# A change to a kernel

A Trainium2 kernel in raw Bass. Each change is traced through the code before it is run; then its result is given, and at the end why.

## The inputs

From the reference program:

~~~python
kernel_name = 'mk_conv_attn_hybrid_d2_conv_nchw128_r4_519542'
~~~

The reference program's inputs, by name, type and shape:

~~~text
x: float32 [8, 32, 16, 16]
L0_conv_offset_w: float32 [18, 32, 3, 3]
L0_conv_offset_b: float32 [18]
L0_conv_weight: float32 [32, 32, 3, 3]
L0_conv_bias: float32 [32]
L1_attn_W_in: float32 [32, 128]
L1_attn_W_delta: float32 [64, 64]
L1_attn_W_B: float32 [64, 64]
L1_attn_W_C: float32 [64, 64]
L1_attn_W_out: float32 [64, 32]
L1_attn_A: float32 [64, 64]
L1_attn_D: float32 [64]
L1_ffn_ffn_w1: float32 [33, 19, 32, 128]
L1_ffn_ffn_b1: float32 [33, 19, 128]
L1_ffn_ffn_w2: float32 [33, 19, 128, 32]
L1_ffn_ffn_b2: float32 [33, 19, 32]
L1_ffn_wq: float32 [33, 19, 32, 32]
L1_ffn_wk: float32 [33, 19, 32, 32]
L1_ffn_wv: float32 [33, 19, 32, 32]
L1_ffn_wo: float32 [33, 19, 32, 32]
L1_ffn_attn_mask: bool [33, 19]
L1_ffn_ffn_mask: bool [33, 19]
~~~

## The kernel

This version passes the check below. Parts that the changes do not touch are left out, as marked.

~~~python
from contextlib import ExitStack
import concourse.bass as bass
from concourse import mybir
B, C, HW = 8, 32, 256
SIDE = 16
PAIRS, HALVES = 4, 2
TAPS = 9
OFFS = 2 * TAPS
DI = 64
LAYERS, OPS, HID = 33, 19, 128
TOK = HALVES * HW
SEQ = PAIRS * HW
GN_EPS = 1e-5
BANK = 512
GROUPS, PER = 4, 16
def columns(sizes):
    at, out = 0, {}
    for name, size in sizes:
        out[name] = (at, at + size)
        at += size
    return out, at
CONST, CONST_W = columns([("offset_b", 1), ("conv_b", 1), ("level", SIDE), ("ident", 128),
                          ("centre", 128), ("pairs", PAIRS), ("onehot", HALVES * (2 * PER - 1)), ("grid", TOK)])
SSM, SSM_W = columns([("w_xs", PAIRS * DI), ("w_delta", 128), ("w_b", 128), ("w_c", 128),
                      ("w_gate", PAIRS * HALVES * 128), ("w_out", HALVES * C), ("a", DI)])
def hybrid_kernel(nc, x, const, offset_w, conv_w, ssm_w, spread_w, masks, steps, w_attn, w_up, w_down, out):
    f32, bf16, i32, u32, u8 = (mybir.dt.float32, mybir.dt.bfloat16, mybir.dt.int32, mybir.dt.uint32, mybir.dt.uint8)
    ALU = mybir.AluOpType
    ACT = mybir.ActivationFunctionType
    AX = mybir.AxisListType
    SCALE = 1.0 / C ** 0.5
    ctx = ExitStack()
    with ctx:
        def sb(name, shape, dt=f32):
            return ctx.enter_context(nc.sbuf_tensor(name, shape, dt))
        def sem(name):
            return ctx.enter_context(nc.semaphore(name))
# ... lines 38 to 51 left out
        t2 = sb("t2", [128, TOK])
# ... lines 53 to 59 left out
        fin = sb("fin", [128, TOK])
# ... lines 61 to 69 left out
        def region(phase, n):
            a = used[phase]
            used[phase] = a + n
            assert used[phase] <= 31 * 1024
            return pool[:, a:a + n]
        PADDED = SIDE + 2
        HATS = 8 * 6 * SIDE
# ... lines 77 to 95 left out
        wat = region("ffn", 128)
        wup = region("ffn", HID + 4)[:, 0:HID + 1]
        wdn = region("ffn", C + 4)[:, 0:C + 1]
# ... lines 99 to 105 left out
        hid = region("ffn", PAIRS * TOK).rearrange("p (q n) -> p q n", q=PAIRS)
# ... lines 107 to 111 left out
        tab = sb("tab", [1, OPS * 3 * LAYERS])
        cand = sb("cand", [1, 3 * LAYERS])
        best = sb("best", [1, 4])
        cur = sb("cur", [1, 1])
        ctl = sb("ctl", [1, 4], i32)
        first_hid = sb("first_hid", [128, 1])
        ps = ctx.enter_context(nc.psum_tensor("ps", [128, 8 * BANK], f32))
        def bank(i, n=1):
            return ps[:, i * BANK:(i + n) * BANK]
        SLOTS = 3
        def on_pool(e):
            return e % GROUPS == GROUPS - 1 and e < DI - 1
        def on_dve_upto(e):
            return sum(not on_pool(i) for i in range(e + 1))
        def slot(e):
            return bank(2 + 2 * ((e + 2) % SLOTS), 2)
# ... lines 128 to 153 left out
        eps_set = sem("eps_set")
        late_scanned, late_prod_ready = sem("late_scanned"), sem("late_prod_ready")
        h_ready, row_done, ctl_step, ctl_words, ctl_ready, ctl_read, held = map(
            sem, ["h_ready", "row_done", "ctl_step", "ctl_words", "ctl_ready", "ctl_read", "held"])
        w_attn_in, w_up_in, w_down_in = sem("w_attn_in"), sem("w_up_in"), sem("w_down_in")
        bd_ready, qkv_done, qv_ready, k_ready, score_done, max_ready, exp_done, probT_done, probT_ready = map(
            sem, ["bd_ready", "qkv_done", "qv_ready", "k_ready", "score_done", "max_ready", "exp_done", "probT_done",
                  "probT_ready"])
        pv_done, ri_wide_ready, ri_turn_done, ri_turned_ready, head_ready, attn_out, attn_step = map(
            sem, ["pv_done", "ri_wide_ready", "ri_turn_done", "ri_turned_ready", "head_ready", "attn_out", "attn_step"])
        relu_table, exp_table = sem("relu_table"), sem("exp_table")
        up_done, act_relu, down_done, step_over = map(sem, ["up_done", "act_relu", "down_done", "step_over"])
        first_up_done, first_relu = sem("first_up_done"), sem("first_relu")
        fin_ready = [sem(f"fin_ready{half}") for half in range(HALVES)]
        out_stored = sem("out_stored")
        block = ctx.enter_context(nc.Block())
        ROWS = 3
        def sampling_chunk(eng, it, j):
            eng.wait_ge(hat_ready, it + 1)
            if it:
                eng.wait_ge(samp_turned, 6 * (it - 1) + 2 * j + 2)
            now = hat[:, it, :, 2 * j:2 * j + 2, :]
            eng.tensor_tensor(samp[j].rearrange("p c (y x) -> p c y x", y=SIDE),
                              now[:, :, 0, :].unsqueeze(3).broadcast_to([128, 8, SIDE, SIDE]),
                              now[:, :, 1, :].unsqueeze(2).broadcast_to([128, 8, SIDE, SIDE]),
                              ALU.mult).then_inc(samp_made[j], 1)
        def column_half(c):
            return slice(c * BANK, (c + 1) * BANK)
        def turn_bank(q):
            return 4 if q == PAIRS - 1 else 2
        def hold(eng, semaphore, value):
            eng.wait_ge(semaphore, value)
            eng.sem_inc(held, 1)
        def load_control(eng, regs):
            eng.load(regs, ctl[0:1, 0:4])
            eng.sem_inc(ctl_read, 1)
        def store(eng, half):
            eng.dma_start(out[half], fin[:, half * HW:(half + 1) * HW]).then_inc(out_stored, 16)
        def control_registers(eng, tag):
            return [eng.alloc_register(f"{tag}_{n}") for n in ("layer", "op", "attn", "ffn")]
        def counters(eng, tag):
            regs = [eng.alloc_register(f"{tag}_{n}") for n in ("steps", "attns", "ffns")]
            for r in regs:
                eng.reg_mov(r, 0)
            return regs
        @block.sync
        def _(sp):
            for half in range(HALVES):
                sp.dma_start(xq[:, half * HW:(half + 1) * HW], x[half]).then_inc(x_in, 16)
            sp.dma_start(offw[:, :], offset_w).then_inc(offw_in, 16)
            sp.dma_start(cst[:, :], const).then_inc(const_in, 16)
            sp.dma_start(convw[:, :], conv_w).then_inc(convw_in, 16)
            sp.dma_start(ssmw[:, :], ssm_w).then_inc(ssmw_in, 16)
            sp.dma_start(spread[:, :], spread_w).then_inc(spread_in, 16)
            sp.dma_start(mask8[:, :], masks).then_inc(ctl_in, 16)
            sp.dma_start(stepno[:, :], steps).then_inc(ctl_in, 16)
            for p, groups in ((0, (0, 1)), (1, (0, 1)), (2, (0, 1)), (0, (2,)), (1, (2,)), (2, (2,)),
                              (0, (3,)), (1, (3,)), (2, (3,))):
                sp.wait_ge(part_ready[p], 2)
                for g in groups:
                    sp.dma_start(stack[32 * p:32 * p + 32, g * SEQ:(g + 1) * SEQ],
                                 pieces[p][32 * g:32 * g + 32, :]).then_inc(stack_in[g], 16)
            regs = control_registers(sp, "sp")
            steps_done, _, _ = counters(sp, "sp")
            layer, op = regs[0], regs[1]
            sp.wait_ge(ctl_ready, 1)
            load_control(sp, regs)
            with sp.While(lambda: sp.snap(layer) < LAYERS):
                with sp.If(sp.snap(steps_done) > 0):
                    hold(sp, step_over, sp.snap(steps_done))
                sp.reg_add(steps_done, steps_done, 1)
                at = sp.snap(sp.snap(layer) * OPS + sp.snap(op), min_val=0, max_val=LAYERS * OPS - 1)
                sp.dma_start(wup, w_up[bass.ds(at, 1), :, :].rearrange("o c n -> (o c) n").unsqueeze(0)
                             .broadcast_to([PAIRS, C, HID + 1])).then_inc(w_up_in, 16)
                sp.dma_start(wdn, w_down[bass.ds(at, 1), :, :].rearrange("o c n -> (o c) n")).then_inc(w_down_in, 16)
                hold(sp, w_up_in, sp.snap(steps_done) * 16)
                hold(sp, w_down_in, sp.snap(steps_done) * 16)
                hold(sp, ctl_ready, sp.snap(steps_done) + 1)
                load_control(sp, regs)
            sp.wait_ge(fin_ready[0], 1)
            store(sp, 0)
            sp.wait_ge(out_stored, 16 * HALVES)
        @block.gpsimd
        def _(pool_e):
            pool_e.memset(ones[:, :], 1.0).then_inc(table_input, 1)
            pool_e.memset(eps[:, :], GN_EPS).then_inc(eps_set, 1)
            pool_e.memset(zero_bf[:, :], 0.0).then_inc(zero_set, 1)
            pool_e.memset(xpad, 0.0).then_inc(pad_zeroed, 1)
            pool_e.memset(wbd[:, :, :], 0.0).then_inc(wbd_zeroed, 1)
            pool_e.wait_ge(spread_in, 16)
            pool_e.tensor_copy(picks[:, :].rearrange("p (j b d) -> p b j d", j=PER, b=HALVES),
                               spread[:, :].rearrange("p (b j) -> p b j", b=HALVES).unsqueeze(3)
                               .broadcast_to([96, HALVES, PER, DI])).then_inc(picks_ready, 1)
            pool_e.wait_ge(const_in, 16)
            onehot = part["onehot"].rearrange("p (b w) -> p b w", b=HALVES)
            pool_e.tensor_copy(chosen[:, 0:2 * PER - 1], onehot[:, 0, :]).then_inc(chosen_ready, 1)
            pool_e.tensor_copy(chosen[:, 2 * PER - 1:], onehot[:, 1, PER - 1:]).then_inc(chosen_ready, 1)
            pool_e.tensor_copy(row0_picks[:, :].rearrange("p (k d) -> p k d", k=GROUPS * HALVES),
                               ident.rearrange("p (k j) -> p k j", j=PER)[:, :, 0].unsqueeze(2)
                               .broadcast_to([128, GROUPS * HALVES, DI])).then_inc(row0_picks_ready, 1)
            for it in range(HALVES * ROWS):
                sampling_chunk(pool_e, it, 2)
            pool_e.wait_ge(c_ready, 1)
            def product(e):
                j, g = divmod(e, GROUPS)
                if j >= 2:
                    pool_e.wait_ge(prod_summed, j - 1)
                pool_e.wait_ge(scanned, e + 1)
                return prod[GROUPS * (j % 2) + g], state[e % GROUPS]
            def added(j):
                e = GROUPS * j + GROUPS - 1
                pool_e.wait_ge(delta_copied, j + 1)
                if j:
                    pool_e.wait_ge(scanned, e - GROUPS + 1)
                pool_e.tensor_tensor(dbx[e % GROUPS], bx, delta_wide[j % 2], ALU.mult).then_inc(pool_dbx_ready, 1)
            pool_e.wait_ge(bx_ready, 1)
            for e in range(DI - 2):
                j, g = divmod(e, GROUPS)
                to, of = product(e)
                pool_e.tensor_tensor(to, of, cn, ALU.mult).then_inc(prod_ready, 1)
                if g == 0 and j < PER - 1:
                    added(j)
            to, of = product(DI - 2)
            for c in range(2):
                pool_e.tensor_tensor(to[:, column_half(c)], of[:, column_half(c)], cn[:, column_half(c)],
                                     ALU.mult).then_inc(late_prod_ready, 1)
        @block.scalar
        def _(act):
            def bring_in(function, n):
                act.activation(unused[:, 0:1], ones[:, :], function).then_inc(act_step, 1)
                act.wait_ge(act_step, n)
# ... lines 285 to 287 left out
            act.wait_ge(gn_var, 2)
            act.activation(gsd[:, :], mv[:, :, 1], ACT.Sqrt, bias=eps[:, :]).then_inc(gn_sd, 1)
            def evacuate_filters(n):
                half, side = divmod(n, 2)
                for two in range(2):
                    act.wait_ge(z_done, 2 * n + two + 1)
                    act.activation(zs[:, half, 2 * two:2 * two + 2, side, :], bank(3 + 2 * two, 2)
                                   .rearrange("p (q k) -> p q k", q=2)[:, :, 0:TAPS * C], ACT.Copy).then_inc(z_ready, 1)
            def hats(i):
                act.wait_ge(hat_abs, i + 1)
                v = hat[:, i, :, :, :].rearrange("p c o y -> p (c o y)")
                act.activation(v, v, ACT.Relu, bias=1.0, scale=-1.0).then_inc(hat_ready, 1)
            evacuate_filters(0)
            evacuate_filters(1)
# ... lines 302 to 316 left out
            def layer_norm(n):
                act.wait_ge(ln_cen, n + 1)
                act.activation(sq[:, :], bank(1), ACT.Square).then_inc(ln_sq, 1)
                act.wait_ge(ln_var, n + 1)
                act.activation(root[:, :], bank(2)[:, 0:16], ACT.Sqrt, bias=eps[:, :]).then_inc(ln_sd, 1)
            layer_norm(0)
            act.wait_ge(xs_done, 1)
# ... lines 324 to 334 left out
            def copy_delta(e):
                j = e // GROUPS
                act.wait_ge(delta_spread, e + 1)
                if j >= 2:
                    act.wait_ge(pool_dbx_ready, j - 1)
                act.activation(delta_wide[j % 2], slot(e), ACT.Copy).then_inc(delta_copied, 1)
            for e in range(DI):
# ... lines 342 to 345 left out
                if on_pool(e):
                    act.wait_ge(delta_copied, j + 1)
                else:
                    act.wait_ge(dbx_ready, on_dve_upto(e))
                act.activation(decay[:, :, 1:HW], decay[:, :, 1:HW], ACT.Exp,
                               scale=wt["a"][:, PER * g + j:PER * g + j + 1]).then_inc(da_ready, 1)
                act.activation(decay[:, :, 0], zero_bf[:, 0:PAIRS], ACT.Copy).then_inc(da_ready, 1)
            act.wait_ge(gate_in_done, 1)
            act.activation(gate, slot(DI - 3), ACT.Silu).then_inc(gate_ready, 1)
            bring_in(ACT.Sqrt, 3)
            layer_norm(1)
            regs = control_registers(act, "act")
            steps_done, attns, ffns = counters(act, "act")
            act.wait_ge(ctl_ready, 1)
            load_control(act, regs)
            with act.While(lambda: act.snap(regs[0]) < LAYERS):
                act.reg_add(steps_done, steps_done, 1)
                with act.If(act.snap(regs[2]) > 0):
                    a = act.snap(attns)
                    at = act.snap(act.snap(regs[0]) * OPS + act.snap(regs[1]), min_val=0, max_val=LAYERS * OPS - 1)
                    act.dma_start(wat, w_attn[bass.ds(at, 1), :, :].rearrange("o c n -> (o c) n").unsqueeze(0)
                                  .broadcast_to([PAIRS, C, 128])).then_inc(w_attn_in, 16)
                    act.activation(unused[:, 1:2], ones[:, :], ACT.Exp).then_inc(exp_table, 1)
                    act.wait_ge(exp_table, a + 1)
                    act.wait_ge(qkv_done, 3 * a + 1)
                    act.activation(qs, bank(0), ACT.Copy).then_inc(qv_ready, 1)
                    act.wait_ge(qkv_done, 3 * a + 3)
                    act.activation(vs, bank(2), ACT.Copy).then_inc(qv_ready, 1)
                    for q in range(PAIRS):
                        act.wait_ge(max_ready, PAIRS * a + q + 1)
                        if q >= 2:
                            act.wait_ge(probT_done, PAIRS * a + q - 1)
                        for c in range(4):
                            i = 4 * q + c
                            act.activation(es[q % 2][:, c, :], bank(4 + 2 * (q % 2), 2)[:, c * HW:(c + 1) * HW],
                                           ACT.Exp, bias=nm[:, i:i + 1], scale=SCALE,
                                           accum_out=sm[:, i:i + 1]).then_inc(exp_done, 1)
                    act.wait_ge(ri_turn_done, a + 1)
                    act.activation(ri_turned, bank(1), ACT.Copy).then_inc(ri_turned_ready, 1)
                    act.reg_add(attns, attns, 1)
                with act.If(act.snap(regs[3]) > 0):
                    f = act.snap(ffns)
                    act.activation(unused[:, 2:3], ones[:, :], ACT.Relu).then_inc(relu_table, 1)
                    act.wait_ge(relu_table, f + 1)
                    act.wait_ge(w_down_in, act.snap(steps_done) * 16)
                    for q in range(PAIRS):
                        act.wait_ge(up_done, PAIRS * f + q + 1)
                        act.activation(hid[:, q, :], bank(4 + q), ACT.Relu, bias=wdn[:, C:C + 1]).then_inc(act_relu, 1)
                    act.wait_ge(down_done, f + 1)
                    act.activation(h[:, :], bank(0), ACT.Identity, bias=wup[:, HID:HID + 1]).then_inc(h_ready, 1)
                    act.reg_add(ffns, ffns, 1)
                hold(act, h_ready, 1 + act.snap(attns) + act.snap(ffns))
                act.sem_inc(step_over, 1)
                hold(act, ctl_ready, act.snap(steps_done) + 1)
                load_control(act, regs)
            act.wait_ge(fin_ready[1], 1)
            store(act, 1)
        @block.vector
        def _(dve):
            made = [0]
            def step(ins):
                ins.then_inc(dve_step, 1)
                made[0] += 1
            def settle():
                dve.wait_ge(dve_step, made[0])
            dve.wait_ge(x_in, 16 * HALVES)
            for half in range(HALVES):
                step(dve.bn_stats(stats[:, half, :], xq[:, half * HW:(half + 1) * HW]))
# ... lines 414 to 430 left out
            dve.wait_ge(const_in, 16)
            dve.scalar_tensor_tensor(off, bank(2), part["offset_b"], part["grid"], ALU.add, ALU.add)\
               .then_inc(off_ready, 1)
            def distances(i):
                kk, half = divmod(i, HALVES)
                pos = bank(1)[:, half * HW:(half + 1) * HW].rearrange("p (c o) -> p c o", c=8)[:, :, 6 * kk:6 * kk + 6]
                v = hat[:, i, :, :, :]
                dve.tensor_tensor(v, pos.unsqueeze(3).broadcast_to([128, 8, 6, SIDE]),
                                  part["level"].unsqueeze(1).unsqueeze(1).broadcast_to([128, 8, 6, SIDE]),
                                  ALU.subtract).then_inc(hat_diff, 1)
                dve.wait_ge(hat_diff, i + 1)
                flat = v.rearrange("p c o y -> p (c o y)")
                dve.scalar_tensor_tensor(flat, flat, -1.0, flat, ALU.mult, ALU.max).then_inc(hat_abs, 1)
            dve.wait_ge(offT_done, 1)
            for half in range(HALVES):
# ... lines 446 to 451 left out
            dve.wait_ge(conv_done, 1)
            dve.tensor_scalar(t1[:, :], bank(0), part["conv_b"], None, ALU.add).then_inc(ln_in, 1)
            def layer_norm(n, dst):
                dve.wait_ge(ln_sq, n + 1)
                step(dve.tensor_copy(cen[:, :], bank(1)))
                dve.wait_ge(ln_sd, n + 1)
                step(dve.reciprocal(inv[:, :], root[:, :]))
                settle()
                dve.tensor_copy(inv_wide[:, :].rearrange("p (k c) -> p k c", k=16),
                                inv[:, :].unsqueeze(2).broadcast_to([128, 16, C])).then_inc(ln_inv, 1)
                dve.wait_ge(ln_turned, n + 1)
                return dve.tensor_tensor(dst[:, :], cen[:, :], bank(2), ALU.mult)
# ... lines 464 to 486 left out
            def added(e):
                dve.wait_ge(delta_spread, e + 1)
                if e >= GROUPS:
                    dve.wait_ge(scanned, e - GROUPS + 1)
                dve.tensor_tensor(dbx[e % GROUPS], bx, slot(e), ALU.mult).then_inc(dbx_ready, 1)
            def scan(e):
                if on_pool(e):
                    dve.wait_ge(pool_dbx_ready, e // GROUPS + 1)
                else:
                    dve.wait_ge(dbx_ready, on_dve_upto(e))
                dve.wait_ge(da_ready, 2 * e + 2)
                if e >= GROUPS:
                    dve.wait_ge(prod_ready, e - GROUPS + 1)
                dve.tensor_tensor_scan(state[e % GROUPS], slot(e), dbx[e % GROUPS], 0.0, ALU.mult, ALU.add)\
                   .then_inc(scanned, 1)
            added(0)
# ... lines 503 to 509 left out
            for c in range(2):
                dve.tensor_tensor_scan(state[-1][:, column_half(c)], slot(DI - 1)[:, column_half(c)],
                                       dbx[-1][:, column_half(c)], 0.0, ALU.mult, ALU.add).then_inc(late_scanned, 1)
                dve.wait_ge(late_scanned, c + 1)
                dve.wait_ge(prod_summed, PER - 2)
# ... lines 515 to 522 left out
            for half in range(HALVES):
                ins = dve.tensor_tensor(t2[:, half * HW:(half + 1) * HW], t1[:, half * HW:(half + 1) * HW],
                                        bank(2)[:, half * HW:(half + 1) * HW], ALU.add)
                if half:
                    ins.then_inc(ln_in, 1)
                else:
                    step(ins)
            settle()
            layer_norm(1, h).then_inc(h_ready, 1)
            regs = control_registers(dve, "dve")
            steps_done, attns, ffns = counters(dve, "dve")
            op_reg = dve.alloc_register("dve_chosen")
            def next_step(n):
                hold(dve, row_done, n + 1)
                c = 6 * n
                row = bank(3)[0:1, 0:OPS]
                dve.max(top[:, :], row).then_inc(ctl_step, 1)
                hold(dve, ctl_step, c + 1)
                dve.max_index(idx[:, :], top[:, :], row).then_inc(ctl_step, 1)
                hold(dve, ctl_step, c + 2)
                dve.load([op_reg], idx[0:1, 0:1])
                op = dve.snap(op_reg, min_val=0, max_val=OPS - 1)
                v = cand[:, :].rearrange("p (s l) -> p s l", s=3)
                dve.scalar_tensor_tensor(v, stepno[:, 0:LAYERS].unsqueeze(1).broadcast_to([1, 3, LAYERS]), cur[:, 0:1],
                                         tab[:, bass.ds(op * (3 * LAYERS), 3 * LAYERS)]
                                         .rearrange("p (s l) -> p s l", s=3), ALU.is_gt, ALU.mult).then_inc(ctl_step, 1)
                dve.wait_ge(ctl_step, c + 3)
                dve.tensor_reduce(best[:, 0:3], v, AX.X, ALU.max).then_inc(ctl_step, 1)
                dve.wait_ge(ctl_step, c + 4)
                dve.tensor_scalar(cur[:, :], best[:, 0:1], -1.0, float(LAYERS), ALU.mult, ALU.add).then_inc(ctl_step, 1)
                dve.wait_ge(ctl_read, 3 * n + 1)
                dve.tensor_scalar(ctl[:, 2:4], best[:, 1:3], best[:, 0:1], None, ALU.is_equal).then_inc(ctl_step, 1)
            def publish(n):
                dve.tensor_copy(ctl[:, 1:2], idx[:, 0:1]).then_inc(ctl_words, 1)
                dve.wait_ge(ctl_step, 6 * n + 5)
                dve.tensor_copy(ctl[:, 0:1], cur[:, :]).then_inc(ctl_words, 1)
                dve.wait_ge(ctl_words, 2 * n + 2)
                dve.wait_ge(ctl_step, 6 * n + 6)
                dve.sem_inc(ctl_ready, 1)
                dve.load(regs, ctl[0:1, 0:4])
            dve.sem_inc(ctl_read, 1)
            next_step(0)
            publish(0)
            with dve.While(lambda: dve.snap(regs[0]) < LAYERS):
                dve.reg_add(steps_done, steps_done, 1)
                with dve.If(dve.snap(regs[2]) > 0):
                    a = dve.snap(attns)
                    dve.wait_ge(w_attn_in, 16 * a + 16)
                    dve.wait_ge(wbd_zeroed, 1)
                    for q in range(PAIRS):
                        s = slice(C * q, C * q + C)
                        dve.tensor_copy(wbd[s, :, s], wat[s, :].rearrange("p (w n) -> p w n", w=4))\
                           .then_inc(bd_ready, 1)
                    dve.wait_ge(qkv_done, 3 * a + 2)
                    dve.tensor_copy(ks, bank(1)).then_inc(k_ready, 1)
                    chain = [0]
                    def attention_step(ins):
                        ins.then_inc(attn_step, 1)
                        chain[0] += 1
                        dve.wait_ge(attn_step, 5 * a + chain[0])
                    def maxima(q):
                        dve.wait_ge(score_done, PAIRS * a + q + 1)
                        m = slice(4 * q, 4 * q + 4)
                        attention_step(dve.tensor_reduce(mx[:, m], bank(4 + 2 * (q % 2), 2)
                                                         .rearrange("p (c k) -> p c k", c=4), AX.X, ALU.max))
                        dve.tensor_scalar(nm[:, m], mx[:, m], -SCALE, None, ALU.mult).then_inc(max_ready, 1)
                    def turned(q):
                        dve.wait_ge(probT_done, PAIRS * a + q + 1)
                        dve.tensor_copy(pt[q % 2], bank(turn_bank(q), 2)).then_inc(probT_ready, 1)
# ... lines 592 to 599 left out
                    dve.tensor_copy(ri_wide.rearrange("p (c q d) -> p c q d", c=4, q=PAIRS),
                                    ri.rearrange("p (q c) -> p c q", q=PAIRS).unsqueeze(3)
                                    .broadcast_to([128, 4, PAIRS, C])).then_inc(ri_wide_ready, 1)
                    turned(PAIRS - 1)
                    dve.wait_ge(ri_turned_ready, a + 1)
                    dve.wait_ge(pv_done, a + 1)
                    dve.tensor_tensor(ot, bank(0), ri_turned, ALU.mult).then_inc(head_ready, 1)
                    dve.wait_ge(attn_out, a + 1)
                    dve.tensor_copy(h[:, :], bank(1)).then_inc(h_ready, 1)
                    dve.reg_add(attns, attns, 1)
                with dve.If(dve.snap(regs[3]) > 0):
                    f = dve.snap(ffns)
                    dve.wait_ge(w_down_in, dve.snap(steps_done) * 16)
                    dve.wait_ge(first_up_done, f + 1)
                    dve.tensor_scalar(first_hid[:, :], bank(1)[:, 0:1], wdn[:, C:C + 1], 0.0, ALU.add, ALU.max)\
                       .then_inc(first_relu, 1)
                    dve.reg_add(ffns, ffns, 1)
                k = dve.snap(steps_done)
                next_step(k)
                publish(k)
            hold(dve, h_ready, 1 + dve.snap(attns) + dve.snap(ffns))
            for half in range(HALVES):
                cols = slice(half * HW, (half + 1) * HW)
                dve.tensor_tensor(fin[:, cols], t2[:, cols], h[:, cols], ALU.add).then_inc(fin_ready[half], 1)
        @block.tensor
        def _(pe):
            def quad(q):
                return slice(C * q, C * q + C)
            def offset_taps(taps):
                for t in taps:
                    dy, dx = divmod(t, 3)
                    ins = pe.matmul(bank(2), offw[:, t * 128:(t + 1) * 128], xpad[:, :, dy:dy + SIDE, dx:dx + SIDE],
                                    start=t == 0, stop=t == TAPS - 1)
                return ins
            def filters(n):
                half, side = divmod(n, 2)
                for q in range(PAIRS):
                    if n > 1 and q == 0:
                        keep_warm(4)
                    if n and q % 2 == 0:
                        pe.wait_ge(z_ready, 2 * n - 1 + q // 2)
                    px = xn[quad(q), half * HW + side * 128:half * HW + side * 128 + 128]
                    ins = pe.matmul(bank(3 + q)[:, 0:TAPS * C], px, convw[quad(q), :], start=True, stop=True)
                    if q % 2:
                        ins.then_inc(z_done, 1)
            def keep_warm(n, at=7):
                for _ in range(n):
                    pe.matmul(bank(at), zero_bf[:, 0:128], zero_bf[:, :], start=True, stop=True)
            pe.wait_ge(zero_set, 1)
            keep_warm(12)
# ... lines 650 to 662 left out
            pe.wait_ge(x_in, 16 * HALVES)
            pe.matmul(bank(0), ident, xq[:, :], start=True, stop=False)
            pe.wait_ge(z_ready, 8)
            def turn(it, j):
                pe.wait_ge(samp_made[j], it + 1)
                for side in range(2):
# ... lines 669 to 671 left out
                    for q in range(2):
                        for hh in range(2):
                            for t in range(2):
                                at = q * BANK + hh * HW + t * 128
                                ins = pe.transpose(bank(2 + 2 * (s % 3), 2)[:, at:at + 128],
                                                   samp[j][:, 4 * t + 2 * side + q, hh * 128:hh * 128 + 128], ident)
                    ins.then_inc(samp_turned, 1)
            def tap_sum(it, j):
                kk, half = divmod(it, HALVES)
                k = 3 * kk + j
                pe.wait_ge(turned_ready, 6 * it + 2 * j + 2)
                for hh in range(2):
                    for q in range(PAIRS):
                        ins = pe.matmul(bank(0)[quad(q), half * HW:(half + 1) * HW],
                                        zs[:, half, q, hh, k * C:(k + 1) * C],
                                        sampT[j][:, q, hh, :], start=False, stop=False)
                ins.then_inc(chunk_summed, 1)
# ... lines 689 to 693 left out
            tap_sum(*chunks[-1])
            pe.matmul(bank(0), zero_bf[:, 0:128], zero_bf[:, :], start=False, stop=True).then_inc(conv_done, 1)
            def layer_norm(n, src):
                pe.wait_ge(ln_in, n + 1)
                pe.matmul(bank(1), part["centre"], src[:, :], start=True, stop=True).then_inc(ln_cen, 1)
                keep_warm(4)
                pe.wait_ge(ln_sq, n + 1)
# ... lines 701 to 709 left out
            layer_norm(0, t1)
            def project(at, weights, inc):
                for c in range(2):
                    pe.matmul(bank(at + c), weights, xs[:, column_half(c)], start=True, stop=True).then_inc(inc, 1)
            pe.wait_ge(ssmw_in, 16)
            pe.wait_ge(ln_out, 1)
# ... lines 716 to 721 left out
            def gate_input(q):
                for half in range(HALVES):
                    at = (HALVES * q + half) * 128
                    ins = pe.matmul(slot(DI - 3)[:, q * HW:(q + 1) * HW], wt["w_gate"][:, at:at + 128],
                                    tn[:, half * HW:(half + 1) * HW], start=half == 0, stop=half == 1)
                return ins
# ... lines 728 to 733 left out
            def spread_row0(g):
                for p in range(3):
                    for c in range(2):
                        if g == 0:
                            pe.wait_ge(part_ready[p], c + 1)
                        ins = pe.matmul(slot(g)[:, column_half(c)], row0_picks[:, g * 128:(g + 1) * 128],
                                        pieces[p][:, column_half(c)], start=p == 0, stop=p == 2)
                ins.then_inc(delta_spread, 1)
            def spread_delta(e):
# ... lines 743 to 754 left out
                for c in range(2):
                    ins = pe.matmul(slot(e)[:, column_half(c)], picks[:, j * 128:(j + 1) * 128],
                                    stack[0:96, g * SEQ + c * BANK:g * SEQ + (c + 1) * BANK], start=True, stop=True)
                ins.then_inc(delta_spread, 1)
            def add_products(j, c):
                for g in range(GROUPS):
                    ins = pe.matmul(bank(c)[quad(g), :], chosen[:, PER - 1 - j:3 * PER - 1 - j],
                                    prod[GROUPS * (j % 2) + g][:, column_half(c)], start=False, stop=j == PER - 1)
                return ins
            for e in range(DI):
                spread_delta(e)
                j, g = divmod(e, GROUPS)
                if e == 2:
                    pe.wait_ge(bx_ready, 1)
                    for c in range(2):
                        pe.matmul(bank(c), zero_bf[:, 0:128], zero_bf[:, :], start=True, stop=False)
                    pe.wait_ge(chosen_ready, 2)
                if j and g == 3:
# ... lines 773 to 786 left out
            for q in range(PAIRS):
                pe.wait_ge(gated_ready, q // 2 + 1)
                for half in range(HALVES):
                    ins = pe.matmul(bank(2)[quad(q), half * HW:(half + 1) * HW],
                                    wt["w_out"][:, half * C:(half + 1) * C],
                                    gated[:, q * HW:(q + 1) * HW], start=True, stop=True)
            ins.then_inc(mix_done, 1)
            layer_norm(1, t2)
            regs = control_registers(pe, "pe")
            steps_done, attns, ffns = counters(pe, "pe")
            def first_token(n):
                pe.wait_ge(h_ready, n)
                pe.matmul(bank(3)[0:1, 0:32], h[:, 0:1], ident[:, 0:C], start=True, stop=True).then_inc(row_done, 1)
            first_token(1)
            keep_warm(14)
            pe.wait_ge(ctl_ready, 1)
            load_control(pe, regs)
            with pe.While(lambda: pe.snap(regs[0]) < LAYERS):
                pe.reg_add(steps_done, steps_done, 1)
                keep_warm(10)
                with pe.If(pe.snap(regs[2]) > 0):
                    a = pe.snap(attns)
                    keep_warm(9)
                    pe.wait_ge(bd_ready, PAIRS * a + PAIRS)
                    pe.wait_ge(h_ready, 1 + a + pe.snap(ffns))
                    for w in range(2):
                        pe.matmul(bank(w), wbd[:, w, :], h[:, :], start=True, stop=True).then_inc(qkv_done, 1)
                    for c in range(4):
                        ins = pe.matmul(bank(2)[:, c * 128:(c + 1) * 128], h[:, c * 128:(c + 1) * 128], wbd[:, 2, :],
                                        start=True, stop=True)
                    ins.then_inc(qkv_done, 1)
                    pe.wait_ge(qv_ready, 2 * a + 1)
                    pe.wait_ge(k_ready, a + 1)
                    def scores(q):
                        if q >= 2:
                            pe.wait_ge(exp_done, 16 * a + 4 * q - 4)
                        for half in range(HALVES):
                            for t in range(2):
                                c0 = half * HW + t * 128
                                ins = pe.matmul(bank(4 + 2 * (q % 2) + half)[:, t * HW:(t + 1) * HW],
                                                qs[quad(q), c0:c0 + 128], ks[quad(q), half * HW:(half + 1) * HW],
                                                start=True, stop=True)
                        ins.then_inc(score_done, 1)
                    def turn_probabilities(q):
                        pe.wait_ge(exp_done, 16 * a + 4 * q + 4)
                        if 0 < q < PAIRS - 1:
                            pe.wait_ge(probT_ready, PAIRS * a + q)
                        for half in range(HALVES):
                            for kt in range(2):
                                for t in range(2):
                                    at = ((half * 2 + kt) * 2 + t) * 128
                                    ins = pe.transpose(bank(turn_bank(q), 2)[:, at:at + 128],
                                                       es[q % 2][:, 2 * half + t, kt * 128:kt * 128 + 128], ident)
                        ins.then_inc(probT_done, 1)
                    def values_times_probabilities(q0):
                        pe.wait_ge(probT_ready, PAIRS * a + q0 + 2)
                        for half in range(HALVES):
                            for kt in range(2):
                                for q in (q0, q0 + 1):
                                    v0 = (2 * half + kt) * 128 + C * q
                                    ins = pe.matmul(bank(0)[quad(q), half * HW:(half + 1) * HW], vs[:, v0:v0 + C],
                                                    pt[q % 2][:, (2 * half + kt) * HW:(2 * half + kt + 1) * HW],
                                                    start=kt == 0, stop=kt == 1)
                        return ins
# ... lines 851 to 859 left out
                    turn_probabilities(3)
                    pe.wait_ge(ri_wide_ready, a + 1)
                    for c in range(4):
                        ins = pe.transpose(bank(1)[:, c * 128:(c + 1) * 128], ri_wide[:, c * 128:(c + 1) * 128], ident)
                    ins.then_inc(ri_turn_done, 1)
                    values_times_probabilities(2).then_inc(pv_done, 1)
                    keep_warm(4)
                    pe.wait_ge(head_ready, a + 1)
                    pe.matmul(bank(1), wbd[:, 3, :], ot, start=True, stop=True).then_inc(attn_out, 1)
                    keep_warm(4)
                    pe.reg_add(attns, attns, 1)
                with pe.If(pe.snap(regs[3]) > 0):
                    f = pe.snap(ffns)
                    pe.wait_ge(w_up_in, pe.snap(steps_done) * 16)
                    pe.wait_ge(h_ready, 1 + pe.snap(attns) + f)
                    pe.matmul(bank(1)[:, 0:1], wup[quad(0), 0:HID], h[quad(0), 0:1], start=True, stop=True)\
                      .then_inc(first_up_done, 1)
                    for q in range(PAIRS):
                        pe.matmul(bank(4 + q), wup[quad(q), 0:HID], h[quad(q), :], start=True, stop=True)\
                          .then_inc(up_done, 1)
                    pe.wait_ge(w_down_in, pe.snap(steps_done) * 16)
                    pe.wait_ge(first_relu, f + 1)
                    pe.matmul(bank(3)[0:1, 0:C], first_hid[:, :], wdn[:, 0:C], start=True, stop=False)
                    pe.matmul(bank(3)[0:1, 0:C], wup[quad(0), HID:HID + 1], ident[quad(0), 0:C], start=False, stop=True)\
                      .then_inc(row_done, 1)
                    for q in range(PAIRS):
                        pe.wait_ge(act_relu, PAIRS * f + q + 1)
                        ins = pe.matmul(bank(0)[quad(q), :], wdn[:, 0:C], hid[:, q, :], start=True, stop=True)
                    ins.then_inc(down_done, 1)
                    pe.reg_add(ffns, ffns, 1)
                with pe.If(pe.snap(regs[3]) < 1):
                    first_token(1 + pe.snap(attns) + pe.snap(ffns))
                keep_warm(6)
                hold(pe, ctl_ready, pe.snap(steps_done) + 1)
                load_control(pe, regs)
def _constants(np):
    level = np.arange(SIDE, dtype=np.float32)
    grid = np.zeros((PAIRS, C, HALVES, SIDE, SIDE), np.float32)
    for k in range(TAPS):
        kh, kw = divmod(k, 3)
# ... lines 900 to 905 left out
    for half in range(HALVES):
        onehot[half, :, half, PER - 1] = 1.0
    return {"pairs": pairs, "onehot": onehot.reshape(128, -1), "level": np.tile(level, (128, 1)),
            "ident": np.eye(128, dtype=np.float32), "centre": centre,
            "grid": grid.reshape(128, TOK)}
def _packed(np, where, width, parts):
    out = np.zeros((128, width), np.float32)
    for name, (a, b) in where.items():
        out[:, a:b] = parts[name]
    return out
def kernel(**inputs):
# ... lines 917 to 921 left out
    def quad_rows(a):
        return np.tile(a, (PAIRS, 1))
    def block_diagonal(a, n):
        out = np.zeros((n, a.shape[0], n, a.shape[1]), a.dtype)
        for i in range(n):
            out[i, :, i] = a
        return out.reshape(n * a.shape[0], n * a.shape[1])
    def group_columns(a):
        bd = block_diagonal(a, HALVES).reshape(128, HALVES, GROUPS, PER)
        return bd.transpose(0, 2, 1, 3).reshape(128, 128)
# ... lines 932 to 941 left out
    for half in range(HALVES):
# ... lines 943 to 945 left out
    for half in range(HALVES):
        w_gate[:, half, :, half] = w_in[:, DI:].reshape(C, GROUPS, PER)
    ssm = {"w_xs": block_diagonal(w_in[:, :DI], PAIRS), "w_delta": group_columns(g["L1_attn_W_delta"]),
           "w_b": block_diagonal(g["L1_attn_W_B"], HALVES), "w_c": block_diagonal(g["L1_attn_W_C"], HALVES),
           "w_gate": block_diagonal(w_gate.reshape(C, -1), PAIRS),
           "w_out": w_out.reshape(128, HALVES * C), "a": np.tile(g["L1_attn_A"].T, (HALVES, 1))}
# ... lines 952 to 954 left out
    w_attn = np.concatenate([g[f"L1_ffn_{w}"].reshape(n, C, C) for w in ("wq", "wk", "wv", "wo")], axis=2)
    w_up = np.concatenate([g["L1_ffn_ffn_w1"].reshape(n, C, HID), g["L1_ffn_ffn_b2"].reshape(n, C, 1)], axis=2)
    w_down = np.concatenate([g["L1_ffn_ffn_w2"].reshape(n, HID, C), g["L1_ffn_ffn_b1"].reshape(n, HID, 1)], axis=2)
    arrays = {
# ... lines 959 to 962 left out
        "spread_dram": np.tile(np.eye(32, dtype=np.float32), (3, 1)).astype(ml_dtypes.bfloat16),
# ... lines 964 to 968 left out
    aps = [nc.dram_tensor(k, a.shape, mybir.dt.from_np(a.dtype), kind="ExternalInput").ap() for k, a in arrays.items()]
    out = nc.dram_tensor("out_dram", (B, C, HW), mybir.dt.float32, kind="ExternalOutput").ap()
# ... lines 971 to 975 left out
~~~

## The check

Each version is built for the chip and then run in the instruction-level simulator with its race detector on. The run must end, and the outputs must be finite and agree with the reference within bounds. A version can fail by a data race, a semaphore race, a deadlock, NaN or inf, wrong values, a read of memory that it has not written, or a refusal by the build. The simulator fills memory that was never written with NaN and refuses most reads of bytes that still belong to an earlier tile.

## Change 1, to the kernel above

~~~diff
--- before.py
+++ after.py
@@ -163,7 +163,8 @@
             sem, ["pv_done", "ri_wide_ready", "ri_turn_done", "ri_turned_ready", "head_ready", "attn_out", "attn_step"])
         relu_table, exp_table = sem("relu_table"), sem("exp_table")
         up_done, act_relu, down_done, step_over = map(sem, ["up_done", "act_relu", "down_done", "step_over"])
-        first_up_done, first_relu = sem("first_up_done"), sem("first_relu")
+        first_up_done, first_relu, dve_relu = sem("first_up_done"), sem("first_relu"), sem("dve_relu")
+        second_half = sem("second_half")
         fin_ready = [sem(f"fin_ready{half}") for half in range(HALVES)]
         out_stored = sem("out_stored")
         block = ctx.enter_context(nc.Block())
@@ -214,15 +215,22 @@
                     sp.dma_start(stack[32 * p:32 * p + 32, g * SEQ:(g + 1) * SEQ],
                                  pieces[p][32 * g:32 * g + 32, :]).then_inc(stack_in[g], 16)
             regs = control_registers(sp, "sp")
-            steps_done, _, _ = counters(sp, "sp")
+            steps_done, attns, _ = counters(sp, "sp")
             layer, op = regs[0], regs[1]
             sp.wait_ge(ctl_ready, 1)
             load_control(sp, regs)
             with sp.While(lambda: sp.snap(layer) < LAYERS):
+                at = sp.snap(sp.snap(layer) * OPS + sp.snap(op), min_val=0, max_val=LAYERS * OPS - 1)
+                with sp.If(sp.snap(regs[2]) > 0):
+                    with sp.If(sp.snap(attns) > 0):
+                        hold(sp, bd_ready, sp.snap(attns) * PAIRS)
+                    sp.dma_start(wat, w_attn[bass.ds(at, 1), :, :].rearrange("o c n -> (o c) n").unsqueeze(0)
+                                 .broadcast_to([PAIRS, C, 128])).then_inc(w_attn_in, 16)
+                    sp.reg_add(attns, attns, 1)
                 with sp.If(sp.snap(steps_done) > 0):
                     hold(sp, step_over, sp.snap(steps_done))
+                    hold(sp, fin_ready[1], sp.snap(steps_done) + 1)
                 sp.reg_add(steps_done, steps_done, 1)
-                at = sp.snap(sp.snap(layer) * OPS + sp.snap(op), min_val=0, max_val=LAYERS * OPS - 1)
                 sp.dma_start(wup, w_up[bass.ds(at, 1), :, :].rearrange("o c n -> (o c) n").unsqueeze(0)
                              .broadcast_to([PAIRS, C, HID + 1])).then_inc(w_up_in, 16)
                 sp.dma_start(wdn, w_down[bass.ds(at, 1), :, :].rearrange("o c n -> (o c) n")).then_inc(w_down_in, 16)
@@ -230,7 +238,7 @@
                 hold(sp, w_down_in, sp.snap(steps_done) * 16)
                 hold(sp, ctl_ready, sp.snap(steps_done) + 1)
                 load_control(sp, regs)
-            sp.wait_ge(fin_ready[0], 1)
+            hold(sp, fin_ready[0], sp.snap(steps_done) + 1)
             store(sp, 0)
             sp.wait_ge(out_stored, 16 * HALVES)
         @block.gpsimd
@@ -362,9 +370,6 @@
                 act.reg_add(steps_done, steps_done, 1)
                 with act.If(act.snap(regs[2]) > 0):
                     a = act.snap(attns)
-                    at = act.snap(act.snap(regs[0]) * OPS + act.snap(regs[1]), min_val=0, max_val=LAYERS * OPS - 1)
-                    act.dma_start(wat, w_attn[bass.ds(at, 1), :, :].rearrange("o c n -> (o c) n").unsqueeze(0)
-                                  .broadcast_to([PAIRS, C, 128])).then_inc(w_attn_in, 16)
                     act.activation(unused[:, 1:2], ones[:, :], ACT.Exp).then_inc(exp_table, 1)
                     act.wait_ge(exp_table, a + 1)
                     act.wait_ge(qkv_done, 3 * a + 1)
@@ -388,17 +393,22 @@
                     act.activation(unused[:, 2:3], ones[:, :], ACT.Relu).then_inc(relu_table, 1)
                     act.wait_ge(relu_table, f + 1)
                     act.wait_ge(w_down_in, act.snap(steps_done) * 16)
-                    for q in range(PAIRS):
+                    for q in range(1, PAIRS):
                         act.wait_ge(up_done, PAIRS * f + q + 1)
                         act.activation(hid[:, q, :], bank(4 + q), ACT.Relu, bias=wdn[:, C:C + 1]).then_inc(act_relu, 1)
+                    n = act.snap(steps_done)
+                    hold(act, fin_ready[1], n)
                     act.wait_ge(down_done, f + 1)
-                    act.activation(h[:, :], bank(0), ACT.Identity, bias=wup[:, HID:HID + 1]).then_inc(h_ready, 1)
+                    act.activation(h[:, HW:], bank(2)[:, 0:HW], ACT.Identity, bias=wup[:, HID:HID + 1])\
+                       .then_inc(second_half, 1)
+                    hold(act, fin_ready[0], n + 1)
+                    act.activation(h[:, 0:HW], bank(0)[:, 0:HW], ACT.Identity, bias=wup[:, HID:HID + 1]).then_inc(h_ready, 1)
                     act.reg_add(ffns, ffns, 1)
                 hold(act, h_ready, 1 + act.snap(attns) + act.snap(ffns))
                 act.sem_inc(step_over, 1)
                 hold(act, ctl_ready, act.snap(steps_done) + 1)
                 load_control(act, regs)
-            act.wait_ge(fin_ready[1], 1)
+            hold(act, fin_ready[1], act.snap(steps_done) + 1)
             store(act, 1)
         @block.vector
         def _(dve):
@@ -532,6 +542,7 @@
             regs = control_registers(dve, "dve")
             steps_done, attns, ffns = counters(dve, "dve")
             op_reg = dve.alloc_register("dve_chosen")
+            had_ffn = dve.alloc_register("dve_had_ffn")
             def next_step(n):
                 hold(dve, row_done, n + 1)
                 c = 6 * n
@@ -563,8 +574,15 @@
             dve.sem_inc(ctl_read, 1)
             next_step(0)
             publish(0)
+            def sums_with_residual():
+                for half in range(HALVES):
+                    cols = slice(half * HW, (half + 1) * HW)
+                    dve.tensor_tensor(fin[:, cols], t2[:, cols], h[:, cols], ALU.add).then_inc(fin_ready[half], 1)
+            dve.wait_ge(h_ready, 1)
+            sums_with_residual()
             with dve.While(lambda: dve.snap(regs[0]) < LAYERS):
                 dve.reg_add(steps_done, steps_done, 1)
+                dve.reg_mov(had_ffn, regs[3])
                 with dve.If(dve.snap(regs[2]) > 0):
                     a = dve.snap(attns)
                     dve.wait_ge(w_attn_in, 16 * a + 16)
@@ -613,14 +631,23 @@
                     dve.wait_ge(first_up_done, f + 1)
                     dve.tensor_scalar(first_hid[:, :], bank(1)[:, 0:1], wdn[:, C:C + 1], 0.0, ALU.add, ALU.max)\
                        .then_inc(first_relu, 1)
+                    dve.wait_ge(up_done, PAIRS * f + 1)
+                    dve.tensor_scalar(hid[:, 0, :], bank(4), wdn[:, C:C + 1], 0.0, ALU.add, ALU.max).then_inc(dve_relu, 1)
                     dve.reg_add(ffns, ffns, 1)
                 k = dve.snap(steps_done)
                 next_step(k)
                 publish(k)
-            hold(dve, h_ready, 1 + dve.snap(attns) + dve.snap(ffns))
-            for half in range(HALVES):
-                cols = slice(half * HW, (half + 1) * HW)
-                dve.tensor_tensor(fin[:, cols], t2[:, cols], h[:, cols], ALU.add).then_inc(fin_ready[half], 1)
+                with dve.If(dve.snap(had_ffn) > 0):
+                    hold(dve, down_done, dve.snap(ffns))
+                    for half in range(HALVES):
+                        cols = slice(half * HW, (half + 1) * HW)
+                        if half:
+                            hold(dve, second_half, dve.snap(ffns))
+                        dve.scalar_tensor_tensor(fin[:, cols], bank(2 * half)[:, 0:HW], wup[:, HID:HID + 1], t2[:, cols],
+                                                 ALU.add, ALU.add).then_inc(fin_ready[half], 1)
+                with dve.If(dve.snap(had_ffn) < 1):
+                    hold(dve, h_ready, 1 + dve.snap(attns) + dve.snap(ffns))
+                    sums_with_residual()
         @block.tensor
         def _(pe):
             def quad(q):
@@ -805,10 +832,11 @@
                 pe.reg_add(steps_done, steps_done, 1)
                 keep_warm(10)
                 with pe.If(pe.snap(regs[2]) > 0):
-                    a = pe.snap(attns)
+                    a, n = pe.snap(attns), pe.snap(steps_done)
                     keep_warm(9)
                     pe.wait_ge(bd_ready, PAIRS * a + PAIRS)
                     pe.wait_ge(h_ready, 1 + a + pe.snap(ffns))
+                    hold(pe, fin_ready[1], n)
                     for w in range(2):
                         pe.matmul(bank(w), wbd[:, w, :], h[:, :], start=True, stop=True).then_inc(qkv_done, 1)
                     for c in range(4):
@@ -869,22 +897,32 @@
                     keep_warm(4)
                     pe.reg_add(attns, attns, 1)
                 with pe.If(pe.snap(regs[3]) > 0):
-                    f = pe.snap(ffns)
+                    f, n = pe.snap(ffns), pe.snap(steps_done)
                     pe.wait_ge(w_up_in, pe.snap(steps_done) * 16)
                     pe.wait_ge(h_ready, 1 + pe.snap(attns) + f)
                     pe.matmul(bank(1)[:, 0:1], wup[quad(0), 0:HID], h[quad(0), 0:1], start=True, stop=True)\
                       .then_inc(first_up_done, 1)
-                    for q in range(PAIRS):
+                    def up(q):
                         pe.matmul(bank(4 + q), wup[quad(q), 0:HID], h[quad(q), :], start=True, stop=True)\
                           .then_inc(up_done, 1)
+                    up(0)
+                    up(1)
                     pe.wait_ge(w_down_in, pe.snap(steps_done) * 16)
                     pe.wait_ge(first_relu, f + 1)
                     pe.matmul(bank(3)[0:1, 0:C], first_hid[:, :], wdn[:, 0:C], start=True, stop=False)
                     pe.matmul(bank(3)[0:1, 0:C], wup[quad(0), HID:HID + 1], ident[quad(0), 0:C], start=False, stop=True)\
                       .then_inc(row_done, 1)
+                    up(2)
+                    up(3)
+                    hold(pe, fin_ready[1], n)
                     for q in range(PAIRS):
-                        pe.wait_ge(act_relu, PAIRS * f + q + 1)
-                        ins = pe.matmul(bank(0)[quad(q), :], wdn[:, 0:C], hid[:, q, :], start=True, stop=True)
+                        if q == 0:
+                            pe.wait_ge(dve_relu, f + 1)
+                        else:
+                            pe.wait_ge(act_relu, (PAIRS - 1) * f + q)
+                        for half in range(HALVES):
+                            ins = pe.matmul(bank(2 * half)[quad(q), 0:HW], wdn[:, 0:C],
+                                            hid[:, q, half * HW:(half + 1) * HW], start=True, stop=True)
                     ins.then_inc(down_done, 1)
                     pe.reg_add(ffns, ffns, 1)
                 with pe.If(pe.snap(regs[3]) < 1):
~~~

### Trace

1. The hunks, in order.
- New semaphores `dve_relu`, `second_half`.
- SP: the `wat` load moves here with `attns` and a hold on `bd_ready`. A hold on `fin_ready[1]` comes before the `wup`/`wdn` loads, and the final hold is on `fin_ready[0]`.
- ACT: `wat` load gone; `hid` for q = 1..3 only; `h` written in two halves from banks 2 and 0; final hold on `fin_ready[1]`.
- DVE: register `had_ffn`; `fin` summed once before the loop and once per step; `hid[:, 0, :]` made from bank 4.
- PE: holds on `fin_ready[1]`; up matmuls split around the row matmuls; down matmuls into banks 0 and 2, 256 columns each.

2. Counts of `fin_ready`. DVE increments each half once before the loop and once per step, in either the `had_ffn` branch or the other. After step k each stands at k+1. SP, at the top of its iteration for step k+1, has `steps_done` = k and holds `steps_done + 1` = k+1, so step k is finished. ACT and PE increment `steps_done` first, so in step k their n is k: `hold(..., fin_ready[1], n)` means step k-1 is done, and `fin_ready[0], n + 1` means this step's half 0. For k=1 the hold is on 1, met by the sum before the loop. After the last step, 33 at most, the stores need `steps_done + 1`, the last increment. Only DVE increments these and nothing clears them.

3. Can `had_ffn` be stale? `dve.reg_mov(had_ffn, regs[3])` runs at the top of the iteration, before `publish(k)` reloads `regs`. The tail therefore tests the step just run, and `ffns` was already raised, so `hold(dve, down_done, dve.snap(ffns))` is this step's down product.

4. Do the waits form a ring in an FFN step k? PE: `up(0)`, `up(1)`, `first_relu`, row matmuls, `up(2)`, `up(3)`, hold on the earlier step's `fin_ready[1]`, down matmuls. DVE: `first_relu`, `up_done` 4f+1, `dve_relu`, then `row_done`, publish, `down_done`, fin half 0, `second_half`, fin half 1. ACT: `up_done` 4f+2..4f+4, `fin_ready[1]` ≥ k, `down_done`, half 1 of `h`, `fin_ready[0]` ≥ k+1, half 0. DVE's half 0 needs only `down_done`, and ACT's `second_half` does not need DVE's half 0. No ring there.
 `ctl_read >= 3n+1` for n=k needs the loads made before step k. ACT, PE and SP have each made k loads by then, and SP's k-th needs nothing from step k. SP's hold before step k's weights needs only step k-1's `fin_ready[1]`. No ring closes across steps.

5. Relu counts. ACT increments `act_relu` three times per FFN; PE waits `(PAIRS - 1) * f + q`: f=0 gives 1, 2, 3; f=1 gives 4, 5, 6; f=32 gives 97, 98, 99. ACT's `range(1, PAIRS)` with `PAIRS * f + q + 1` takes 2, 3, 4 at f=0, matching PE's order of `up_done`. `dve_relu` is f+1. These agree.

6. Banks in the FFN. Does any pair of engines meet? DVE reads bank 4 after its own `up_done`, while ACT reads 5, 6, 7 and PE moves to 1 and 3. After `down_done`, DVE reads bank 0 while ACT reads bank 2; `second_half` then gives DVE bank 2, and `fin_ready[0]` gives ACT bank 0. The Trainium skill says two engines in one bank and quadrant collide even for reads; these two waits separate the reads. Before the next overwrite of banks 0 and 2, PE holds `fin_ready[1]`, which includes DVE's reads and, through `second_half`, ACT's read of bank 2; ACT's read of bank 0 is covered by `h_ready`.
 Attention before FFN in one step: bank 2 was read by ACT for `vs` and by DVE for `pt`, both behind waits leading to `h_ready`. Each down matmul starts and stops by itself in one quadrant of one bank; `first_mm` clears only that bank and written quadrants, as the Trainium skill states, so the four quads do not disturb one another.

7. Is the second half of `h` visible to the next reader, when `h_ready` is attached to the first half only? An attention step reads `h` after the hold on `fin_ready[1]`, which DVE raised after `second_half`. The FFN's up matmuls read `h` before their hold, which looks open. However, they wait `w_up_in` for this step; SP issued that load only after `fin_ready[1]` ≥ k. So `second_half` → fin half 1 → SP → `w_up_in` → PE orders it. A following first-token read touches column 0 only.

8. Writes over `h`. ACT's half 1 waits `down_done`, after PE's up matmuls have read `h`, and holds `fin_ready[1]` ≥ k, after DVE's earlier sum read it. In attention, PE's wait on `fin_ready[1]` precedes `qkv_done`, which DVE waits on before its copy to `h`. Closed by these waits.

9. `wat`. SP waits `bd_ready` ≥ 4·attns before overwriting, so all four block copies of each earlier attention have read it; for the first load `ctl_ready` ≥ 1 stands in front, at the end of the chain through the second layer norm, as for `wup`. One load is in flight per `w_attn_in` value: 16, 32 and so on, matching `16 * a + 16`. `at` comes from the registers loaded for that step, before they reload.

10. `wup` and `wdn`. DVE now reads `wup[:, HID:HID + 1]` late in the tail. Its arrival is ordered by `w_up_in` → PE → `down_done`. Overwriting waits for `step_over` and `fin_ready[1]`; the first-half read reaches SP through `fin_ready[0]` → ACT → `step_over`. DVE's new read of `wdn` has its own `w_down_in` wait, and its end passes by `dve_relu` → `down_done` → ACT → `step_over`.

11. `hid[:, 0, :]`: the previous PE read ended before `down_done`, which DVE held in the earlier tail. `fin` is its own tensor; the stores follow the final increments, and no write comes after. Both matmul and DVE read ranges are 256 columns, written by all four quads first.

12. Operands and arithmetic. `scalar_tensor_tensor` takes one PSUM and one SBUF tensor plus a [128, 1] scalar, so the one-PSUM-input rule in the Trainium skill holds. The result is product + b2 + t2, what `t2 + h` gave. DVE's add then max with 0 is the relu with b1. The initial `fin` sum reads `h` after `h_ready` ≥ 1 and `t2` after `settle()`.

13. Forecast. No fault was found. The riskiest access is PE's FFN read of `h[quad(q), :]` behind `h_ready`; SP's `hold(sp, fin_ready[1], sp.snap(steps_done) + 1)` before the `wup` load orders it as well. Remaining doubt lies in the register move and the left-out lines. A pass is expected.

Verdict before the run: it passes the check (chance of passing: 82 in 100).

### Result

The version passed the check. It also gave the right result on a Trainium2 chip.

## Why change 1 passed

A near version failed with a data race:

~~~text
PsumBankConflict: PSUM bank conflict (core 0): Activation READ(ps) and the earlier DVE READ(ps) both use PSUM bank 0, partitions 0-31, and nothing orders them: the earlier instruction is DVE instruction #192 and engine Activation is only synchronized with DVE instructions through #183.
[cut]
~~~

From that version to this one (the hunks that bear on the fault; 3 others are left out):

~~~diff
--- before.py
+++ after.py
@@ -165,4 +165,5 @@
         up_done, act_relu, down_done, step_over = map(sem, ["up_done", "act_relu", "down_done", "step_over"])
         first_up_done, first_relu, dve_relu = sem("first_up_done"), sem("first_relu"), sem("dve_relu")
+        second_half = sem("second_half")
         fin_ready = [sem(f"fin_ready{half}") for half in range(HALVES)]
         out_stored = sem("out_stored")
@@ -396,7 +397,11 @@
                         act.wait_ge(up_done, PAIRS * f + q + 1)
                         act.activation(hid[:, q, :], bank(4 + q), ACT.Relu, bias=wdn[:, C:C + 1]).then_inc(act_relu, 1)
+                    n = act.snap(steps_done)
+                    hold(act, fin_ready[1], n)
                     act.wait_ge(down_done, f + 1)
-                    hold(act, fin_ready[1], act.snap(steps_done))
-                    act.activation(h[:, :], bank(0), ACT.Identity, bias=wup[:, HID:HID + 1]).then_inc(h_ready, 1)
+                    act.activation(h[:, HW:], bank(2)[:, 0:HW], ACT.Identity, bias=wup[:, HID:HID + 1])\
+                       .then_inc(second_half, 1)
+                    hold(act, fin_ready[0], n + 1)
+                    act.activation(h[:, 0:HW], bank(0)[:, 0:HW], ACT.Identity, bias=wup[:, HID:HID + 1]).then_inc(h_ready, 1)
                     act.reg_add(ffns, ffns, 1)
                 hold(act, h_ready, 1 + act.snap(attns) + act.snap(ffns))
@@ -637,5 +642,7 @@
                     for half in range(HALVES):
                         cols = slice(half * HW, (half + 1) * HW)
-                        dve.scalar_tensor_tensor(fin[:, cols], bank(0)[:, cols], wup[:, HID:HID + 1], t2[:, cols],
+                        if half:
+                            hold(dve, second_half, dve.snap(ffns))
+                        dve.scalar_tensor_tensor(fin[:, cols], bank(2 * half)[:, 0:HW], wup[:, HID:HID + 1], t2[:, cols],
                                                  ALU.add, ALU.add).then_inc(fin_ready[half], 1)
                 with dve.If(dve.snap(had_ffn) < 1):
@@ -914,5 +921,7 @@
                         else:
                             pe.wait_ge(act_relu, (PAIRS - 1) * f + q)
-                        ins = pe.matmul(bank(0)[quad(q), :], wdn[:, 0:C], hid[:, q, :], start=True, stop=True)
+                        for half in range(HALVES):
+                            ins = pe.matmul(bank(2 * half)[quad(q), 0:HW], wdn[:, 0:C],
+                                            hid[:, q, half * HW:(half + 1) * HW], start=True, stop=True)
                     ins.then_inc(down_done, 1)
                     pe.reg_add(ffns, ffns, 1)
~~~

In an FFN step both DVE and ACT read the down product: DVE for `fin`, ACT for `h`. `down_done` releases both at once. The rule is on the Trainium skill's PSUM page: two engines in one bank and quadrant at once collide, reads against reads included. The message applies the same rule to a pair that nothing orders.

In the near version both halves lay in bank 0. ACT read `bank(0)` whole and DVE read `bank(0)[:, cols]`; ACT's `hold(act, fin_ready[1], act.snap(steps_done))` reached only the earlier step's sum. The message names two reads of bank 0, partitions 0-31, with ACT synchronised only through DVE #183 and not #192. That #192 is one of the `scalar_tensor_tensor` reads is likely, not printed.

Here PE writes `bank(2 * half)[quad(q), 0:HW]`. After `down_done` DVE reads bank 0 and ACT bank 2. They then swap: `hold(dve, second_half, dve.snap(ffns))` guards DVE's bank 2 read, and `hold(act, fin_ready[0], n + 1)` guards ACT's bank 0 read. Neither first read waits on the other, so no ring forms. The earlier kernel had no DVE read of the down product. This version was right on the chip; no chip run of the near version is shown.

The trace in hindsight. The forecast was right. Step 6 decided it: it put the two readers in different banks and named both waits of the swap; step 4 showed that the swap makes no ring.

Two statements are false and one is incomplete. Step 12 is incomplete where it says "`t2` after `settle()`": the half 0 add goes through `step`, but half 1 increments `ln_in`, so `settle()` covers half 0 only. Half 1 is ordered through `ln_in`, PE's centre matmul and the `ln_sq` wait in `layer_norm(1, h)`. Step 6 says "PE moves to 1 and 3": bank 1 is written before `up(0)`, and afterwards PE writes banks 5, 3, 6 and 7. Step 7 says that SP issued the `wup` load "only after `fin_ready[1]` ≥ k": that hold stands inside `with sp.If(sp.snap(steps_done) > 0):`, so the load of step 1 does not wait for it; no FFN step has written `h` by then. None of these changes the finding.

The doubt about the register move is settled for the check by the pass.

To carry over. When a second engine is made to read a PSUM result that another engine already reads, check that the two reads are in different banks or quadrants or ordered by a wait, even though neither writes. Where they swap banks, check that each engine's first read does not wait on the other's.
